# A change to a kernel

A Trainium2 kernel in raw Bass. Each change is traced through the code before it is run; then its result is given, and at the end why.

## The inputs

The reference program's inputs, by name, type and shape:

~~~text
x: float32 [4, 256, 256]
fside_BxSxS_0: float32 [4, 256, 256]
cond_512: float32 [4, 64]
L0_cond_w: float32 [256]
L0_cond_u: float32 [256]
L0_ffn_weight1: bfloat16 [704, 256]
L0_ffn_weight2: bfloat16 [704, 256]
L0_ffn_weight3: bfloat16 [256, 704]
L1_cond_w: float32 [256]
L1_cond_u: float32 [256]
L1_ffn_router_w: float32 [256, 8]
L1_ffn_gate_w: float32 [8, 256, 256]
L1_ffn_up_w: float32 [8, 256, 256]
L1_ffn_down_w: float32 [8, 256, 256]
L1_ffn_shared_gate_w: float32 [256, 256]
L1_ffn_shared_up_w: float32 [256, 256]
L1_ffn_shared_down_w: float32 [256, 256]
L2_cond_w: float32 [256]
L2_cond_u: float32 [256]
L2_ffn_w_gate: float32 [1024, 256]
L2_ffn_w_up: float32 [1024, 256]
L2_ffn_w_down: float32 [256, 1024]
L2_ffn_ln_weight: float32 [1024]
L3_cond_w: float32 [256]
L3_cond_u: float32 [256]
L3_ffn_ln1_w: float32 [256]
L3_ffn_ln2_w: float32 [256]
L3_ffn_wq: float32 [256, 2048]
L3_ffn_wk: float32 [256, 2048]
L3_ffn_wv: float32 [256, 2048]
L3_ffn_wo: float32 [2048, 256]
L3_ffn_gate_w: float32 [16, 256]
L3_ffn_eg_w: float32 [16, 176, 256]
L3_ffn_eu_w: float32 [16, 176, 256]
L3_ffn_ed_w: float32 [16, 256, 176]
L3_ffn_sg_w: float32 [352, 256]
L3_ffn_su_w: float32 [352, 256]
L3_ffn_sd_w: float32 [256, 352]
~~~

## The kernel

This version passes the check below. Parts that the changes do not touch are left out, as marked.

~~~python
import math
import struct
from contextlib import ExitStack
import concourse.bass as bass
from concourse import mybir
F32 = mybir.dt.float32
F32R = mybir.dt.float32r
BF16 = mybir.dt.bfloat16
ALU = mybir.AluOpType
ACT = mybir.ActivationFunctionType
AX = mybir.AxisListType
P = 128
# ... lines 13 to 726 left out
def layer1(nc, k, io):
    NT = T // P
    done, k.numbers = k.numbers, []
    with ExitStack() as ctx:
# ... lines 731 to 759 left out
        which = sb("which1", [P, TILES1], F32)
# ... lines 761 to 850 left out
        def _(act):
# ... lines 852 to 869 left out
            def product(j):
                act.wait_ge(h_turned, j + 1)
                if j >= 2:
                    act.wait_ge(down, j - 1)
                act.activation(HF[:, j % 2], banks[3][:, 0:F1], ACT.Copy).then_inc(hf, 1)
# ... lines 875 to 880 left out
            for j in range(TILES1):
# ... lines 882 to 887 left out
                if j >= 1:
                    product(j - 1)
# ... lines 890 to 902 left out
            product(TILES1 - 1)
# ... lines 904 to 1081 left out
def layer2(nc, k, io):
    NT = T // P
    done, k.numbers = k.numbers, []
    with ExitStack() as ctx:
# ... lines 1086 to 1114 left out
        HT = sb("HT2", [P, 2, FF2], BF16)
        OT = sb("OT2", [P, 2, D], F32)
        cond = Cond("l2", sb, sem, residual=True, SG=S)
        (ln_in, made, turn, amx, sx, q32, qb, turnq, qt, gate_up, silu, hid, sq, lnd, hmx, post, root, hr, hq, turnh, ht,
         down, ot, turno) = [sem(n + "_2") for n in """ln_in made turn amx sx q32 qb turnq qt gate_up silu hid sq lnd hmx post
            root hr hq turnh ht down ot turno""".split()]
        token_banks = [(banks[0], banks[1]), (banks[5], banks[7])]
        def turnh_bank(u):
            return half_banks[5] if u < LATE2 else half_banks[u % 2]
        def down_bank(u):
            return (banks[7] if u < LATE2 else banks[2 + u % 2])[:, 0:D]
        LATE2 = NT - EARLY2
        parts = [slice(0, EARLY2), slice(EARLY2, NT)]
        def tokens(n):
            return slice(n * HALF2, (n + 1) * HALF2)
        k.clear(done)
        k.given_back = made
        k.cond3 = Cond("l3", sb, sem, residual=True)
        k.turno2 = turno
        def sync(sp):
            sp.dma_start(LNW[:], io["l2_ln"].to_broadcast([P, FF2])).then_inc(ln_in, 16)
        def gpsimd(pool):
            pool.memset(EPS[:], 1e-6).then_inc(made, 1)
            pool.wait_ge(ln_in, 16)
            for t in range(NT):
                pool.wait_ge(sq, t + 1)
                pool.tensor_tensor(H[:, t], H[:, t], LNW[:], ALU.mult).then_inc(lnd, 1)
        def scalar(act):
            cond_scalar(act, k, cond)
            def turned_back(n):
                act.wait_ge(turnq, n + 1)
                act.activation(QT[:, n].rearrange("p h t -> p (h t)"), half_banks[4 + 2 * n], ACT.Copy).then_inc(qt, 1)
            def gates(t):
                for nh in range(2):
                    q = 2 * t + nh
                    act.wait_ge(gate_up, q + 1)
                    if q >= 2:
                        act.wait_ge(hid, q - 1)
                    act.activation(S[:, nh], banks[2 * nh][:], ACT.Silu, scale=KG[:, t:t + 1]).then_inc(silu, 1)
            def squares(t):
                act.wait_ge(hid, 2 * t + 2)
                if t >= 1:
                    act.wait_ge(sq, t)
                act.activation(SQ[:], H[:, t], ACT.Square, accum_out=ss[:, t:t + 1]).then_inc(sq, 1)
            def roots(n):
                act.wait_ge(made, 1)
                act.wait_ge(sq, parts[n].stop)
                act.activation(rt[:, parts[n]], ss[:, parts[n]], ACT.Sqrt, bias=EPS[:], scale=1.0 / FF2).then_inc(root, 1)
            def product_turned(u):
                act.wait_ge(turnh, u + 1)
                if u >= 2:
                    act.wait_ge(down, u - 1)
                act.activation(HT[:, u % 2], turnh_bank(u), ACT.Copy).then_inc(ht, 1)
            def out(u):
                act.wait_ge(down, u + 1)
                act.wait_ge(turno, u - 1)
                act.wait_ge(post, 6 * (1 + u // EARLY2))
                act.activation(OT[:, u % 2], down_bank(u), ACT.Copy, scale=i2[:, u:u + 1]).then_inc(ot, 1)
            turned_back(0)
            act.wait_ge(sx, 5)
            gates(0)
            turned_back(1)
            for t in range(1, EARLY2):
                if t == HALF2:
                    act.wait_ge(sx, 10)
                gates(t)
                squares(t - 1)
            squares(EARLY2 - 1)
            roots(0)
            for u in range(LATE2):
                t = EARLY2 + u
                gates(t)
# ... lines 1187 to 1195 stand in the diff
            rest = PIECES[FIRST_PIECE2:]
            for n in range(2):
                half = tokens(n)
                for b in range(2):
                    at = HALF2 * n + 2 * b
                    v.wait_ge(turn, 2 * n + b + 1)
                    v.tensor_reduce(AM[:, at:at + 2], token_banks[n][b][:].rearrange("p (t d) -> p t d", d=D), AX.X,
                                    ALU.max, apply_absolute_value=True).then_inc(amx, 1)
                v.wait_ge(amx, 2 * n + 2)
                v.tensor_scalar(AM[:, half], AM[:, half], 1e-5, None, ALU.max).then_inc(sx, 1)
                v.wait_ge(sx, 5 * n + 1)
                v.reciprocal(AR[:, half], AM[:, half]).then_inc(sx, 1)
                v.wait_ge(sx, 5 * n + 2)
                v.tensor_scalar(SX[:, half], AR[:, half], 127.0, None, ALU.mult).then_inc(sx, 1)
                v.wait_ge(sx, 5 * n + 3)
                for i in range(HALF2):
                    t = n * HALF2 + i
                    v.tensor_scalar(Q32[:, n, i * D:(i + 1) * D], token_banks[n][i // 2][:, (i % 2) * D:(i % 2 + 1) * D],
                                    SX[:, t:t + 1], ROUND, ALU.mult, ALU.add).then_inc(q32, 1)
                v.wait_ge(q32, (n + 1) * HALF2)
                v.tensor_scalar(QB[:, half].rearrange("p t d -> p (t d)"), Q32[:, n], ROUND + 127.0, ROUND, ALU.min,
                                ALU.subtract).then_inc(qb, 1)
                v.tensor_scalar(KG[:, half], AM[:, half], KW[:, 0:1], 1.0 / 127.0, ALU.mult, ALU.mult).then_inc(sx, 1)
                v.tensor_scalar(KU[:, half], AM[:, half], KW[:, 1:2], 1.0 / 127.0, ALU.mult, ALU.mult).then_inc(sx, 1)
            def maxima(t):
                v.wait_ge(lnd, t + 1)
                v.tensor_reduce(mx[:, t:t + 1], H[:, t], AX.X, ALU.max, apply_absolute_value=True).then_inc(hmx, 1)
            def hidden(t):
                for nh in range(2):
                    q = 2 * t + nh
                    v.wait_ge(silu, q + 1)
                    v.scalar_tensor_tensor(H[:, t, nh * W:(nh + 1) * W], banks[2 * nh + 1][:], KU[:, t:t + 1],
                                           S[:, nh], ALU.mult, ALU.mult).then_inc(hid, 1)
            def factors(n):
                half = parts[n]
                v.wait_ge(root, n + 1)
                v.reciprocal(rstd[:, half], rt[:, half]).then_inc(post, 1)
                v.wait_ge(post, 6 * n + 1)
                v.wait_ge(hmx, parts[n].stop)
                v.tensor_tensor(m2[:, half], mx[:, half], rstd[:, half], ALU.mult).then_inc(post, 1)
                v.wait_ge(post, 6 * n + 2)
                v.tensor_scalar(m2[:, half], m2[:, half], 1e-5, None, ALU.max).then_inc(post, 1)
                v.wait_ge(post, 6 * n + 3)
                v.reciprocal(m2r[:, half], m2[:, half]).then_inc(post, 1)
                v.wait_ge(post, 6 * n + 4)
                v.scalar_tensor_tensor(s2[:, half], m2r[:, half], 127.0, rstd[:, half], ALU.mult, ALU.mult).then_inc(post, 1)
                v.tensor_scalar(i2[:, half], m2[:, half], KW[:, 2:3], 1.0 / 127.0, ALU.mult, ALU.mult).then_inc(post, 1)
                v.wait_ge(post, 6 * n + 6)
            def rounds(u):
                v.tensor_scalar(H[:, u], H[:, u], s2[:, u:u + 1], ROUND, ALU.mult, ALU.add).then_inc(hr, 1)
                v.wait_ge(hr, u + 1)
                if u >= 2:
                    v.wait_ge(turnh, u - 1)
                v.tensor_scalar(HQ[:, u % 2], H[:, u], ROUND + 127.0, ROUND, ALU.min, ALU.subtract).then_inc(hq, 1)
            def out(u):
                v.wait_ge(down, u + 1)
                v.tensor_scalar(OT[:, u % 2], down_bank(u), i2[:, u:u + 1], None, ALU.mult).then_inc(ot, 1)
            for t in range(EARLY2):
                hidden(t)
                if t >= 2:
                    maxima(t - 2)
            maxima(EARLY2 - 2)
            gain_pieces_done(v, k, rest[0:1])
            maxima(EARLY2 - 1)
            factors(0)
            for u in range(LATE2):
                rounds(u)
                hidden(EARLY2 + u)
            out(0)
            rounds(LATE2)
# ... lines 1266 to 1271 stand in the diff
        def tensor(pe):
            for n in range(2):
                pe.wait_ge(cond.xc, 2 * (n + 1))
                for i in range(HALF2):
                    t = n * HALF2 + i
                    for h in range(KD):
                        at = (i % 2) * D + h * P
                        mm = pe.transpose(token_banks[n][i // 2][:, at:at + P], k.XC[:, h, t * P:(t + 1) * P], k.IDF[:])
                    if i % 2:
                        mm.then_inc(turn, 1)
            def turn_back(n):
                pe.wait_ge(qb, n + 1)
                for h in range(KD):
                    for i in range(HALF2):
                        t = n * HALF2 + i
                        mm = pe.transpose(half_banks[4 + 2 * n][:, h * W + i * P:h * W + (i + 1) * P],
                                          QB[:, t, h * P:(h + 1) * P], k.IDB[:])
                mm.then_inc(turnq, 1)
            def gates(t):
                for nh in range(2):
                    q = 2 * t + nh
                    if q >= 2:
                        pe.wait_ge(hid, q - 1)
                    for o in range(2):
                        for h in range(KD):
                            mm = pe.matmul(banks[2 * nh + o][:], QT[:, t // HALF2, h, (t % HALF2) * P:(t % HALF2 + 1) * P],
                                           WT[:, o, h * FF2 + nh * W:h * FF2 + (nh + 1) * W],
                                           start=(h == 0), stop=(h == KD - 1))
                    mm.then_inc(gate_up, 1)
            def turn_hidden(u):
                pe.wait_ge(hq, u + 1)
                if u == 1:
                    pe.wait_ge(ht, 1)
                if u >= LATE2 + 2:
                    pe.wait_ge(ht, u - 1)
                if u == LATE2:
                    pe.wait_ge(hid, 2 * NT)
                for c in range(CHUNKS2):
                    mm = pe.transpose(turnh_bank(u)[:, c * P:(c + 1) * P], HQ[:, u % 2, c * P:(c + 1) * P], k.IDB[:])
                mm.then_inc(turnh, 1)
            def product(u):
                pe.wait_ge(ht, u + 1)
                if u == 1:
                    pe.wait_ge(ot, 1)
                if u >= LATE2 + 2:
                    pe.wait_ge(ot, u - 1)
                for c in range(CHUNKS2):
                    mm = pe.matmul(down_bank(u), HT[:, u % 2, c * P:(c + 1) * P], WT[:, 2, c * D:(c + 1) * D],
                                   start=(c == 0), stop=(c == CHUNKS2 - 1))
                mm.then_inc(down, 1)
            def back(u):
                pe.wait_ge(ot, u + 1)
                for h in range(KD):
                    mm = pe.transpose(banks[4 + 2 * h + u // HALF2][:, (u % HALF2) * P:(u % HALF2 + 1) * P],
                                      OT[:, u % 2, h * P:(h + 1) * P], k.IDF[:])
                mm.then_inc(turno, 1)
            turn_back(0)
            pe.wait_ge(qt, 1)
            gates(0)
            turn_back(1)
            for t in range(1, EARLY2):
                if t == HALF2:
                    pe.wait_ge(qt, 2)
                gates(t)
            for u in range(LATE2):
                gates(EARLY2 + u)
                turn_hidden(u)
            for u in range(LATE2):
# ... lines 1340 to 1348 stand in the diff
            return turn_hidden, product, back
        return sync, gpsimd, scalar, vector, tensor
HEADS, HD = 16, 128
GROUPS = HEADS // 2
GCOL = 512
BEYOND3 = 7168
EPS3 = 1e-6
class NormTiles:
    def __init__(self, sb):
        self.XH = sb("XH3", [P, KD, T], F32R)
        self.XL = sb("XL3", [P, KD, T], F32R)
        self.HN = sb("HN3", [P, KD, T], F32)
        self.SQ = sb("SQ3", [P, KD, T], F32)
        self.LN = sb("LN3", [P, 2, KD], F32)
        self.ms, self.rt, self.rstd = [sb(n + "3", [P, T // P], F32) for n in ("ms", "rt", "rstd")]
class Norm:
    def __init__(self, name, sem, k, tiles, col, sum_banks, spread_banks):
        self.k, self.t, self.col, self.sum_banks, self.spread_banks = k, tiles, col, sum_banks, spread_banks
        self.sq, self.sums, self.mean, self.root, self.rec, self.spread, self.xn, self.xh, self.xl = [
            sem(f"{n}_{name}") for n in "sq sums mean root rec spread xn xh xl".split()]
    def squares(self, act, n):
        for j in ORDER[2 * n:2 * n + 2]:
            act.activation(chunk(self.t.SQ[:], j), chunk(self.k.XC[:], j), ACT.Square).then_inc(self.sq, 1)
    def add_up(self, pe, n):
        pe.wait_ge(self.sq, 2 * n + 2)
        for t in range(4):
            at = (4 * n + t) * P
            for h in range(KD):
                mm = pe.matmul(self.sum_banks[n][:, t:t + 1], self.t.SQ[:, h, at:at + P], self.k.ONES[:, 0:1],
                               start=(h == 0), stop=(h == KD - 1))
        mm.then_inc(self.sums, 1)
    def means(self, v, n):
        t = slice(4 * n, 4 * n + 4)
        v.wait_ge(self.sums, n + 1)
        v.tensor_scalar(self.t.ms[:, t], self.sum_banks[n][:, 0:4], 1.0 / D, EPS3, ALU.mult, ALU.add).then_inc(self.mean, 1)
    def roots(self, act, n):
        t = slice(4 * n, 4 * n + 4)
        act.wait_ge(self.mean, n + 1)
        act.activation(self.t.rt[:, t], self.t.ms[:, t], ACT.Sqrt).then_inc(self.root, 1)
    def factors(self, v, n):
        t = slice(4 * n, 4 * n + 4)
        v.wait_ge(self.root, n + 1)
        v.reciprocal(self.t.rstd[:, t], self.t.rt[:, t]).then_inc(self.rec, 1)
    def spread_out(self, pe, n):
        pe.wait_ge(self.rec, n + 1)
        for t in range(4):
            mm = pe.matmul(self.spread_banks[n][:, t * P:(t + 1) * P],
                           self.t.rstd[:, 4 * n + t:4 * n + t + 1].to_broadcast([P, P]), self.k.IDF[:], start=True,
                           stop=True)
        mm.then_inc(self.spread, 1)
    def normalise(self, v, n):
        v.wait_ge(self.spread, n + 1)
        for j in ORDER[2 * n:2 * n + 2]:
            v.scalar_tensor_tensor(chunk(self.t.HN[:], j), chunk(self.k.XC[:], j),
                                   self.t.LN[:, self.col, j // 2:j // 2 + 1], self.spread_banks[n][:], ALU.mult,
                                   ALU.mult).then_inc(self.xn, 1)
    def high(self, act, n):
        for i in (2 * n, 2 * n + 1):
            act.wait_ge(self.xn, i + 1)
            j = ORDER[i]
            act.activation(chunk(self.t.XH[:], j), chunk(self.t.HN[:], j), ACT.Copy).then_inc(self.xh, 1)
    def low(self, v, n):
        for i in (2 * n, 2 * n + 1):
            v.wait_ge(self.xh, i + 1)
            j = ORDER[i]
            v.tensor_tensor(chunk(self.t.XL[:], j), chunk(self.t.HN[:], j), chunk(self.t.XH[:], j).bitcast(F32),
                            ALU.subtract).then_inc(self.xl, 1)
HALVES = [(g, h) for g in range(GROUPS - 2) for h in range(2)] + [(g, h) for h in range(2)
                                                                   for g in (GROUPS - 2, GROUPS - 1)]
NHALF = len(HALVES)
PLAN = "H0 S0 S1 H1 O0 N0 O1 S2 D0 H2 T0 N1 S3 N2 D1 T1 N3 D2 A0 T2 A1 T3 D3 A2 D4 A3 D5 H3".split()
PLANS = {0: "K0 S0 S1 D0 H0 N0 S2 H1 T0 N1 D1 T1 S3 N2 D2 A0 H2 T2 N3 D3 A1 T3 A2 D4 A3 D5 H3".split(),
         NHALF - 2: """H0 S0 S1 O0 N0 O1 S2 D0 Q0 H1 T0 N1 S3 N2 D1 M0 T1 N3 D2 A0 R0 T2 A1 T3 D3 A2 H2 D4 A3 D5""".split(),
# ... lines 1422 to 1469 left out
        which, lo = divmod(at, TAIL3)
# ... lines 1471 to 1484 left out
class Packed:
# ... lines 1486 to 1539 left out
        for at, n, pair, which in parts:
# ... lines 1541 to 1551 left out
    def split_high(self, act, i, part):
        act.wait_ge(self.raw_in[i % self.SLOTS], self.raw_count[i])
        if i >= self.SLOTS:
            act.wait_ge(self.down, LAST3[i - self.SLOTS] + 1)
        else:
            act.wait_ge(*self.slot_free[i])
        c = slice(part * GC3, (part + 1) * GC3)
        slot = i % self.SLOTS
        act.activation(self.WH[slot][:, c], self.RAW[slot][:, c], ACT.Copy).then_inc(self.w_high, 1)
# ... lines 1561 to 1595 left out
    def product(self, v, q):
        rows = STEPS3[q][3]
        v.wait_ge(self.silu, q + 1)
        v.wait_ge(self.upped, q + 1)
        if q >= 2:
            v.wait_ge(self.h_high, q - 1)
            v.wait_ge(self.h_low, q - 1)
        v.tensor_tensor(self.H[0:rows, q % 2], self.S[0:rows, q % 2], self.B[0:rows, q % 2],
                        ALU.mult).then_inc(self.hidden, 1)
# ... lines 1605 to 1640 left out
def layer3(nc, k, io, ahead):
    scale = float(HD) ** -0.5
    with ExitStack() as ctx:
# ... lines 1644 to 1648 left out
        NT = T // P
# ... lines 1650 to 1673 left out
        norm = Norm("l3a", sem, k, tiles, 0, (banks[4], banks[5]), (banks[6], banks[7]))
# ... lines 1675 to 1713 left out
        block = ctx.enter_context(nc.Block())
        @block.sync
        def _(sp):
            ahead_sync(sp)
            sp.wait_ge(k.given_back, 1)
            sp.dma_start(RAW[0][:], io["l3_attn"][0]).then_inc(raw_in[0], 16)
            sp.wait_ge(cond.xc, 2)
            sp.dma_start(tiles.LN[:], io["l3_ln"]).then_inc(ln_in, 16)
            sp.wait_ge(cond.xc, NCH)
            sp.dma_start(RAW[1][:], io["l3_attn"][1]).then_inc(raw_in[1], 16)
            for g in range(2, GROUPS):
                sp.wait_ge(w_low, 4 * (g - 1))
                sp.dma_start(RAW[g % 2][:], io["l3_attn"][g]).then_inc(raw_in[g % 2], 16)
            sp.dma_start(RW[:], io["l3_router"]).then_inc(r_in, 16)
            sp.dma_start(routed_d[EXPERTS3:].rearrange("o (a b) -> (o a) b", b=P), k.ONES[0:T // P]).then_inc(sent, 16)
            ex.load_raw(sp, 0)
            ex.load_raw(sp, 1)
            for n in range(2):
                sp.wait_ge(rows, n + 1)
                half = slice(n * W, (n + 1) * W)
                sp.dma_start(routed_d[0:EXPERTS3, half], ROWW[:, half]).then_inc(sent, 16)
                sp.wait_ge(sent, 32 + 16 * n)
                ex.load_tw(sp, 1, half)
                if n == 0:
                    ex.load_raw(sp, 2)
            ex.load_rest(sp)
            for n, j in enumerate(ORDER):
                sp.wait_ge(summed, n + 1)
                sp.dma_start(io["out"][:, j * W:(j + 1) * W], chunk(k.X[:], j)).then_inc(stored, 16)
            sp.wait_ge(stored, 16 * NCH)
        def split_low(eng, g, m):
            eng.wait_ge(w_high, 4 * g + m + 1)
            c = slice(m * GCOL, (m + 1) * GCOL)
            eng.tensor_tensor(WL[g % 2][:, c], RAW[g % 2][:, c], WH[g % 2][:, c].bitcast(F32),
                               ALU.subtract).then_inc(w_low, 1)
        @block.gpsimd
        def _(pool):
            ahead_gpsimd(pool)
            pool.wait_ge(cond.xc, 2)
            pool.memset(MASK[:], 0.0).then_inc(mask, 1)
            pool.wait_ge(mask, 1)
            pool.affine_select(out=MASK[:], in_=MASK[:], compare_op=ALU.is_ge, fill=NEG,
                               base=P, pattern=[[-1, 2 * P]], channel_multiplier=1).then_inc(mask, 1)
            pool.wait_ge(w_low, 4)
            for kind, n, at in all_steps():
                if kind == "H":
                    split_low(pool, at, n)
                    if (n, at) == (0, 1):
                        pool.memset(ex.TW[:, 0], 1.0).then_inc(ex.tw_one, 1)
                if kind == "E":
                    ex.split_low(pool, at, n)
            ex.gpsimd(pool)
        def split_high(act, g, m):
            act.wait_ge(raw_in[g % 2], 16 * (g // 2 + 1))
            if g >= 2:
                before = HALVES.index((g - 2, 1))
                if m < 3:
                    act.wait_ge(proj, 6 * (before + 1))
                else:
                    act.wait_ge(wo, 2 * (before + 1))
            c = slice(m * GCOL, (m + 1) * GCOL)
            act.activation(WH[g % 2][:, c], RAW[g % 2][:, c], ACT.Copy).then_inc(w_high, 1)
        @block.scalar
        def _(act):
            def evacuated(i, c):
                if c % 2 == 0:
                    evacuate(act, i, c, lambda out, in_: act.activation(out, in_, ACT.Copy))
            def exps(n):
                act.wait_ge(rt, ROUTE * n + 2)
                t = slice(4 * n, 4 * n + 4)
                act.activation(PR[:, t], LG[:, t], ACT.Exp).then_inc(ex_, 1)
            def row_weights(n):
# ... lines 1786 to 1806 stand in the diff
                act.wait_ge(cond.res, n + 1)
                sigmoid(act, k, cond, n)
            evacuated(0, 0)
            act.wait_ge(cond.xc, NCH)
            norm.squares(act, 1)
            evacuated(0, 2)
            norm.roots(act, 1)
            evacuated(0, 4)
            norm.high(act, 1)
            for kind, n, at in all_steps()[6:]:
                s = n % 2
                q = 4 * at + n
                if kind == "C":
                    evacuated(at, n)
                if kind == "H":
                    split_high(act, at, n)
                if kind == "E":
                    ex.split_high(act, at, n)
                if kind == "S":
                    act.wait_ge(negmax, q + 1)
                    for i, (a, b) in enumerate(((0, P), (P, 3 * P))):
                        act.activation(EX[:, s, a:b], EX[:, s, a:b], ACT.Exp, bias=nm[:, s, i:i + 1],
                                       scale=scale, accum_out=rs[:, s, i:i + 1]).then_inc(expd, 1)
                if kind == "T":
                    act.wait_ge(turned, q + 1)
                    if q >= 2:
                        act.wait_ge(av, q - 1)
                    act.activation(PT[:, s], banks[4 + s][:, 0:3 * P], ACT.Copy).then_inc(pt, 1)
                if kind == "A":
                    act.wait_ge(av, q + 1)
                    if at >= 2:
                        act.wait_ge(wo, 2 * (at - 1))
                    c = (at % 2) * W + s * SEQ
                    act.activation(AH[:, n // 2, c:c + SEQ], banks[6 + s][:, 0:SEQ], ACT.Copy).then_inc(ah, 1)
                if kind == "Q":
                    act.wait_ge(added, 2 * (NHALF - 2))
                    normb.squares(act, 0)
                if kind == "R":
                    normb.roots(act, 0)
                if kind == "X":
                    act.wait_ge(proj, 6 * (NHALF - 2))
                    normb.high(act, 0)
                if kind == "L":
                    exps(0)
                if kind == "Z":
                    row_weights(0)
                if kind == "V":
                    ex.silu_of(act, n)
                if kind == "G":
                    act.wait_ge(scores, 4 * NHALF)
                    ex.high(act, n)
            ex.high(act, 1)
            act.wait_ge(added, 2 * NHALF)
            normb.squares(act, 1)
            normb.roots(act, 1)
            for q in range(2, len(STEPS3)):
                if q == 5:
                    row_weights(1)
                ex.silu_of(act, q)
                if q == 2:
                    normb.high(act, 1)
                    ex.high(act, 2)
                if q == 3:
                    exps(1)
                    ex.high(act, 3)
                if q >= 5:
                    ex.high(act, q - 1)
                if q in SPLIT3:
                    ex.split_high(act, *SPLIT3[q])
            ex.high(act, len(STEPS3) - 1)
        @block.vector
        def _(v):
            rounds = ahead_vector(v)
            def evacuated(i, c):
                if c % 2 == 1:
                    evacuate(v, i, c, lambda out, in_: v.tensor_copy(out, in_))
            def residual(n):
                j = ORDER[n]
                v.wait_ge(k.turno2, 4 + 4 * (n // 2))
                v.tensor_tensor(chunk(k.X[:], j), chunk(k.X[:], j), banks[4 + j][:], ALU.add).then_inc(cond.res, 1)
            def with_gain(n):
                v.wait_ge(cond.sig, n + 1)
                v.wait_ge(k.g_done, LAYERS * NCH - 1 + n // 3)
                conditioned(v, k, cond, 1, n)
# ... lines 1891 to 1906 stand in the diff
            norm.low(v, 0)
            split_low(v, 0, 3)
            last_gain.reciprocal_of(0)
            residual(2)
            residual(3)
            last_gain.reciprocal_of(1)
            last_gain.quotient()
            with_gain(2)
            with_gain(3)
            evacuated(0, 1)
            evacuated(0, 3)
            norm.means(v, 1)
            norm.factors(v, 1)
            norm.normalise(v, 1)
            evacuated(0, 5)
            v.wait_ge(mask, 2)
            def each(t):
                return t.rearrange("p (t o) -> p t o", o=1).to_broadcast([P, 4, EXPERTS3])
            def logits_read(n):
                at, t = ROUTE * n, slice(4 * n, 4 * n + 4)
                lg = ROUTE_BANK[n][:, 0:4 * EXPERTS3].rearrange("p (t e) -> p t e", e=EXPERTS3)
                v.wait_ge(logits, n + 1)
                v.tensor_reduce(neg[:, t], lg, AX.X, ALU.max).then_inc(rt, 1)
                v.wait_ge(rt, at + 1)
                v.tensor_tensor(LG[:, t], lg, each(neg[:, t]), ALU.subtract).then_inc(rt, 1)
            def routed(n):
                at, t = ROUTE * n, slice(4 * n, 4 * n + 4)
                v.wait_ge(ex_, n + 1)
                v.tensor_reduce(tot[:, t], PR[:, t], AX.X, ALU.add).then_inc(rt, 1)
                v.wait_ge(rt, at + 3)
                v.reciprocal(tot[:, t], tot[:, t]).then_inc(rt, 1)
                v.wait_ge(rt, at + 4)
                v.tensor_tensor(PR[:, t], PR[:, t], each(tot[:, t]), ALU.mult).then_inc(rt, 1)
                v.wait_ge(rt, at + 5)
                for i in range(4 * n, 4 * n + 4):
                    v.max(TOP[:, i], PR[:, i]).then_inc(rt, 1)
                v.wait_ge(rt, at + 9)
                v.memset(TOP[:, t, TOP3:], -1.0).then_inc(rt, 1)
                v.wait_ge(rt, at + 10)
                for i in range(4 * n, 4 * n + 4):
                    v.match_replace(REP[:, i], TOP[:, i], PR[:, i], -1.0).then_inc(rt, 1)
                v.wait_ge(rt, at + 14)
                v.scalar_tensor_tensor(CW[:, t], REP[:, t], 0.0, PR[:, t], ALU.is_lt, ALU.mult).then_inc(rt, 1)
                v.wait_ge(rt, at + 15)
                v.tensor_reduce(tot[:, t], CW[:, t], AX.X, ALU.add).then_inc(rt, 1)
                v.wait_ge(rt, at + 16)
                v.reciprocal(tot[:, t], tot[:, t]).then_inc(rt, 1)
                v.wait_ge(rt, at + 17)
                v.tensor_tensor(CW[:, t], CW[:, t], each(tot[:, t]), ALU.mult).then_inc(rt, 1)
            for kind, n, at in all_steps()[6:]:
                s = n % 2
                q = 4 * at + n
                if kind == "C":
                    evacuated(at, n)
                if kind == "S":
                    v.wait_ge(scores, q + 1)
                    if q >= 2:
                        v.wait_ge(normed, 2 * (q - 1))
                    for i, (a, b) in enumerate(((0, P), (P, 3 * P))):
                        v.tensor_tensor_reduce(EX[:, s, a:b], banks[2 + s][:, a:b], MASK[:, 2 * P - (b - a):],
                                               1.0, NEG, ALU.add, ALU.max,
                                               accum_out=mx[:, s, i:i + 1]).then_inc(rowmax, 1)
                    v.wait_ge(rowmax, 2 * (q + 1))
                    v.tensor_scalar(nm[:, s], mx[:, s], -scale, None, ALU.mult).then_inc(negmax, 1)
                if kind == "N":
                    v.wait_ge(expd, 2 * (q + 1))
                    v.reciprocal(rr[:, s], rs[:, s]).then_inc(recd, 1)
                    v.wait_ge(recd, q + 1)
                    if q >= 2:
                        v.wait_ge(turned, q - 1)
                    for i, (a, b) in enumerate(((0, P), (P, 3 * P))):
                        v.tensor_scalar(PN[:, s, a:b], EX[:, s, a:b], rr[:, s, i:i + 1], None,
# ... lines 1979 to 1993 left out
                if kind == "K" and at == 0:
                    norm.low(v, 1)
# ... lines 1996 to 2004 left out
                if kind == "V":
                    ex.weigh(v, n)
                    ex.product(v, n)
# ... lines 2008 to 2011 left out
            ex.product(v, 2)
# ... lines 2013 to 2015 left out
            ex.product(v, 3)
# ... lines 2017 to 2020 left out
            for q in range(4, len(STEPS3)):
                ex.weigh(v, q)
                if q >= 5:
                    ex.product(v, q - 1)
                if q in OWN3:
                    own(OWN3.index(q))
            ex.product(v, len(STEPS3) - 1)
            v.wait_ge(owned, NCH)
            for n, j in enumerate(ORDER):
                v.wait_ge(ex.down, len(STEPS3) - 1 + n // 2)
                v.tensor_tensor(chunk(k.X[:], j), chunk(k.X[:], j), banks[4 + j][:], ALU.add).then_inc(summed, 1)
        @block.tensor
        def _(pe):
            turn_hidden, product, back = ahead_tensor(pe)
            def bank_free(key):
                if USED_BEFORE.get(key) is None:
                    return
                kind, n, i = USED_BEFORE[key]
                if kind == "C":
                    pe.wait_ge(evac[n % 2], 3 * i + n // 2 + 1)
                elif kind == "O":
                    pe.wait_ge(added, 2 * i + n + 1)
                elif kind == "M":
                    pe.wait_ge(normb.mean, 1)
                elif kind == "X":
                    pe.wait_ge(normb.xn, 2)
                elif kind == "L":
                    pe.wait_ge(rt, 2)
            def project(i, c):
                g, half = HALVES[i]
                slot = g % 2
                if c == 0 and half == 0:
                    pe.wait_ge(w_low, 4 * g + 3)
                if c == 0 and i < 2:
                    pe.wait_ge(norm.xl, 2 * (i + 1))
                bank_free(("C", c, i))
                out = banks[c % 2]
                passes = [(h, x, w) for h in range(KD) for x, w in ((XH, WH), (XL, WH), (XH, WL))]
                if c in (2, 3):
                    for a in range(2):
                        t = 4 * half + 2 * (c - 2) + a
                        for p, (h, x, w) in enumerate(passes):
                            at = 2 * GCOL + h * 2 * HD
                            mm = pe.matmul(out[:, a * 2 * HD:(a + 1) * 2 * HD], x[:, h, t * P:(t + 1) * P],
                                           w[slot][:, at:at + 2 * HD], start=(p == 0), stop=(p == len(passes) - 1))
                else:
                    for p, (h, x, w) in enumerate(passes):
                        at = (c % 4) * GCOL + (h * 2 + c // 4) * HD
                        mm = pe.matmul(out[:], w[slot][:, at:at + HD], x[:, h, half * W:(half + 1) * W],
                                       start=(p == 0), stop=(p == len(passes) - 1))
                mm.then_inc(proj, 1)
            def output(i, m, bank, last=False):
                g, half = HALVES[i]
                if half == 0:
                    pe.wait_ge(w_low, 4 * (g + 1))
                pe.wait_ge(al, 4 * (i + 1))
                if not last:
                    bank_free(("O", m, i))
                for head in range(2):
                    for p, (w, x) in enumerate(((WH, AH), (WH, AL), (WL, AH))):
                        at = 3 * GCOL + head * D + m * P
                        mm = pe.matmul(bank[:], w[g % 2][:, at:at + P], x[:, head, here(i)],
                                       start=(head == 0 and p == 0), stop=(head == 1 and p == 2))
                mm.then_inc(wo, 1)
            def logits_of(n):
                pe.wait_ge(normb.xn, 2 * (n + 1))
                pe.wait_ge(r_in, 16)
                for t in range(4):
                    at = (4 * n + t) * P
                    for h in range(KD):
                        mm = pe.matmul(ROUTE_BANK[n][:, t * EXPERTS3:(t + 1) * EXPERTS3], HN[:, h, at:at + P],
                                       RW[:, h], start=(h == 0), stop=(h == KD - 1))
                mm.then_inc(logits, 1)
            def turn_weights(n):
                pe.wait_ge(rt, ROUTE * (n + 1))
# ... lines 2096 to 2112 stand in the diff
            for c in range(4):
                project(0, c)
            norm.add_up(pe, 1)
            project(0, 4)
            norm.spread_out(pe, 1)
            project(0, 5)
            for kind, n, at in all_steps()[6:]:
                s = n % 2
                q = 4 * at + n
                if kind == "C":
                    project(at, n)
                if kind == "S":
                    for bank in range(2):
                        pe.wait_ge(evac[bank], 3 * at + (1 if n < 2 else 3))
                    if q >= 2:
                        pe.wait_ge(rowmax, 2 * (q - 1))
                    c = (at % 2) * W + s * SEQ
                    out = banks[2 + s]
                    pe.matmul(out[:, 0:P], Q[:, n // 2, c:c + P], K[:, n // 2, c:c + P], start=True, stop=True)
                    pe.matmul(out[:, P:3 * P], Q[:, n // 2, c + P:c + SEQ], K[:, n // 2, c:c + SEQ],
                              start=True, stop=True).then_inc(scores, 1)
                if kind == "T":
                    pe.wait_ge(normed, 2 * (q + 1))
                    if q >= 2:
                        pe.wait_ge(pt, q - 1)
                    for i in range(3):
                        mm = pe.transpose(banks[4 + s][:, i * P:(i + 1) * P], PN[:, s, i * P:(i + 1) * P], k.IDF[:])
                    mm.then_inc(turned, 1)
                if kind == "A":
                    pe.wait_ge(pt, q + 1)
                    pe.wait_ge(evac[s], 3 * at + 2)
                    if q >= 2:
                        pe.wait_ge(al, q - 1)
                    out = banks[6 + s]
                    t, d = 4 * (at % 2) + 2 * s, slice(n // 2 * HD, (n // 2 + 1) * HD)
                    pe.matmul(out[:, 0:SEQ], V[:, t, d], PT[:, s, 0:SEQ], start=True, stop=False)
                    pe.matmul(out[:, P:SEQ], V[:, t + 1, d], PT[:, s, SEQ:3 * P],
                              start=False, stop=True).then_inc(av, 1)
                if kind == "O":
                    output(at, n, banks[n])
                if kind == "W":
                    output(at, n, banks[5 + 2 * n], last=True)
                if kind == "M":
                    bank_free((kind, n, at))
                    normb.add_up(pe, 0)
                if kind == "X":
                    bank_free((kind, n, at))
                    normb.spread_out(pe, 0)
                if kind == "L":
                    bank_free((kind, n, at))
                    logits_of(0)
                if kind == "Z":
                    pe.wait_ge(pt, 4 * NHALF - 1)
                    turn_weights(0)
                if kind == "U" and n == 0:
                    pe.wait_ge(rt, 2)
                    pe.wait_ge(added, 2 * (NHALF - 1))
                    ex.up_pair(pe, 0)
                if kind == "U" and n == 1:
                    pe.wait_ge(rowmax, 8 * NHALF)
                    ex.up_pair(pe, 1)
            pe.wait_ge(rows, 1)
            ex.down_pair(pe, 0)
            ex.down_pair(pe, 1)
            normb.add_up(pe, 1)
            ex.up_pair(pe, 2)
            normb.spread_out(pe, 1)
            ex.up_pair(pe, 3)
            pe.wait_ge(normb.mean, 2)
            logits_of(1)
            ex.down_pair(pe, 2)
            pe.wait_ge(normb.xl, 4)
# ... lines 2185 to 2270 left out
~~~

## The check

Each version is built for the chip and then run in the instruction-level simulator with its race detector on. The run must end, and the outputs must be finite and agree with the reference within bounds. A version can fail by a data race, a semaphore race, a deadlock, NaN or inf, wrong values, a read of memory that it has not written, or a refusal by the build. The simulator fills memory that was never written with NaN and refuses most reads of bytes that still belong to an earlier tile. The race detector takes semaphore waits and drains, with what follows from them, as order. Queue order serves between TensorE's matmuls and transposes, except in the row-tile case below; on another engine it does not order a compute instruction's write after an earlier compute instruction's read, whatever the distance. It also counts as data races, when nothing orders them, two engines on one PSUM bank and 32-partition quadrant, reads included; two matmuls from different row tiles of one tiling mode into one bank and quadrant; and two Pool instructions in which different Q7 cores both read or both write the same 16 partitions, the cores being counted from each operand's start partition. A wait on an engine's compute instruction covers its earlier compute instructions. Most reads of SBUF or PSUM bytes last written under another tensor's name are refused, padding included.

## Change 1, to the kernel above

~~~diff
--- before.py
+++ after.py
@@ -1187,9 +1187,7 @@
                 product_turned(u)
                 squares(t)
             roots(1)
-            for u in (LATE2, LATE2 + 1):
-                product_turned(u)
-                out(u)
+            product_turned(2)
             return product_turned, out
         def vector(v):
             cond_vector(v, k, cond, 0, [banks[4 + j] for j in range(NCH)])
@@ -1266,6 +1264,7 @@
             maxima(EARLY2)
             out(1)
             rounds(LATE2 + 1)
+            rounds(LATE2 + 2)
             maxima(EARLY2 + 1)
             factors(1)
             return rounds
@@ -1340,9 +1339,10 @@
                 product(u)
             turn_hidden(LATE2)
             back(0)
-            turn_hidden(LATE2 + 1)
             product(LATE2)
             back(1)
+            turn_hidden(LATE2 + 1)
+            turn_hidden(LATE2 + 2)
             product(LATE2 + 1)
             back(2)
             back(3)
@@ -1786,21 +1786,26 @@
                 act.wait_ge(cw_turned, n + 1)
                 act.activation(ROWW[:, n * W:(n + 1) * W], TURN_BANK[n][0:EXPERTS3], ACT.Copy).then_inc(rows, 1)
             product_turned, out = ahead_scalar(act)
-            for m in range(4):
-                split_high(act, 0, m)
+            split_high(act, 0, 0)
+            split_high(act, 0, 1)
+            out(2)
+            product_turned(3)
+            split_high(act, 0, 2)
+            product_turned(4)
+            out(3)
+            split_high(act, 0, 3)
+            out(4)
             for n in range(2):
                 act.wait_ge(cond.res, n + 1)
                 sigmoid(act, k, cond, n)
-            product_turned(4)
+            product_turned(5)
             act.wait_ge(cond.xc, 2)
             norm.squares(act, 0)
-            out(4)
             norm.roots(act, 0)
-            product_turned(5)
             product_turned(6)
+            product_turned(7)
             out(5)
             norm.high(act, 0)
-            product_turned(7)
             out(6)
             out(7)
             for n in (2, 3):
@@ -1891,16 +1896,15 @@
             last_gain = GainVector(v, k, LAYERS * NCH - 1)
             residual(0)
             residual(1)
-            rounds(4)
+            rounds(5)
             split_low(v, 0, 0)
+            rounds(6)
             with_gain(0)
             with_gain(1)
-            rounds(5)
-            rounds(6)
+            rounds(7)
             norm.means(v, 0)
             split_low(v, 0, 1)
             norm.factors(v, 0)
-            rounds(7)
             v.wait_ge(ln_in, 16)
             norm.normalise(v, 0)
             split_low(v, 0, 2)
@@ -2096,17 +2100,16 @@
                 for t in range(4):
                     mm = pe.transpose(TURN_BANK[n][0:EXPERTS3, t * P:(t + 1) * P], CW[:, 4 * n + t], k.IDF[:])
                 mm.then_inc(cw_turned, 1)
-            turn_hidden(4)
             product(4)
-            norm.add_up(pe, 0)
             turn_hidden(5)
-            norm.spread_out(pe, 0)
+            back(4)
             turn_hidden(6)
             product(5)
-            back(4)
             turn_hidden(7)
+            norm.add_up(pe, 0)
+            back(5)
+            norm.spread_out(pe, 0)
             product(6)
-            back(5)
             product(7)
             back(6)
             back(7)
~~~

### Trace

1. The hunks in diff order.
 - Layer 2 scalar: the pairs `product_turned(u)`, `out(u)` for LATE2 and LATE2+1 become only `product_turned(2)`. This touches HT, OT, `ht`, `ot`.
 - Layer 2 vector: `rounds(LATE2 + 2)` is added after `rounds(LATE2 + 1)`. This touches H, HQ, `hr`, `hq`.
 - Layer 2 tensor: `turn_hidden(LATE2 + 1)` moves behind `product(LATE2)` and `back(1)`, and `turn_hidden(LATE2 + 2)` is added. This touches banks 0 to 4 and 6, `turnh`, `down`, `turno`.
 - Layer 3 scalar: `out(2)`, `product_turned(3)`, `product_turned(4)`, `out(3)`, `out(4)` go among the four `split_high` calls, and 5, 6, 7 are re-placed.
 - Layer 3 vector: rounds 5, 6, 7 each move earlier and `rounds(4)` leaves.
 - Layer 3 tensor: `turn_hidden(4)` leaves, and backs 4, 5, `norm.add_up` and `norm.spread_out` are reordered.

2. Constants. The old loop ran LATE2 and LATE2+1, and layer 3 went on at 4, so LATE2 = 2, EARLY2 = 6, NT = 8. Every u from 0 to 7 still occurs once. Vector does `rounds` 0 to 4 in layer 2 and 5 to 7 in layer 3. Scalar does `product_turned` 0, 1, 2, then 3 to 7. `out` is 0 and 1 on vector, 2 to 7 on scalar. Tensor does `turn_hidden` 0 to 4, then 5 to 7, products 0 to 3, then 4 to 7, and backs 0 to 3, then 4 to 7.

3. `rounds(4)`: does it overwrite HQ[0] too early? It waits `turnh` >= 3, so `turn_hidden(2)` has read HQ[0]. That transpose needs `hq` >= 3 and `hid` >= 16, both given before. H[:,4] was read by `maxima(4)`, and `factors(0)` waits `hmx` >= 6. s2[4] lies in parts[0], closed by `v.wait_ge(post, 6 * n + 6)`. `rounds(5)` waits `turnh` >= 4, `rounds(6)` >= 5, `rounds(7)` >= 6. s2[6] and s2[7] come from `factors(1)`, already waited for through `post` 12. Closed.

4. Banks and HT. `turn_hidden(4)` writes bank 0 after `ht` >= 3, so `product_turned(2)` has read it. `turn_hidden(3)` is the first such use of bank 1, after `hid` 16 was met by `turn_hidden(2)`. `product_turned(3)` writes HT[1] after `down` >= 2 and `product_turned(4)` writes HT[0] after `down` >= 3. `product(4)` rewrites bank 2 after `ot` >= 3. The count of `ot` at `back(1)` is sound only if `ot` counts in order of u.

5. `ot` is incremented by two engines: vector in `out(0)` and `out(1)`, scalar from `out(2)` on. Is `out(1)` always before `out(2)`? Scalar `out(2)` waits `down` >= 3, `turno` >= 1 and `post` >= 6. `turno` 1 is `back(0)`, which waited only `ot` >= 1. `post` 6 is `factors(0)`, ahead of `out(0)` and `out(1)` on vector. `down` 3 is `product(2)`.

6. Old tensor order: `turn_hidden(2)`, `back(0)`, `turn_hidden(3)`, `product(2)`, `back(1)`. `turn_hidden(3)` waits `hq` >= 4, which is `rounds(3)`, issued on vector after `out(1)`. A wait on an engine's compute instruction covers its earlier compute instructions, so `product(2)`, and with it `out(2)`, followed `out(1)`.

7. New tensor order: `product(0)`, `product(1)`, `turn_hidden(2)`, `back(0)`, `product(2)`, `back(1)`, `turn_hidden(3)`. `turn_hidden(2)` waits `hq` >= 3, which is `rounds(2)`. Vector order is `out(0)`, `rounds(2)`, `maxima(6)`, `out(1)`, `rounds(3)`, so `rounds(2)` stands before `out(1)`. `product(2)` waits `ht` >= 3, from `product_turned(2)`, which waits `turnh` >= 3 and `down` >= 1. None of these needs `out(1)`.

8. Does something on scalar restore the order? Between `product_turned(2)` and `out(2)` stand `split_high(act, 0, 0)` and `(0, 1)`, whose wait is `raw_in[0]` >= 16. That DMA waits `k.given_back` 1, which is `made`, from a Pool memset. `roots(1)` waits `sq` 8, resting on `hid` 16, met before `out(0)`. Nothing covers `out(1)`. The Trainium architecture page says each engine has its own instruction stream and that they synchronise only through semaphores, so vector's `out(1)` may still be waiting in `maxima(6)` for `lnd` >= 7, or running, when scalar's `out(2)` increments.

9. Consequence at `back(1)`: it waits `ot` >= 2. After `out(0)` has given 1, the second increment can be `out(1)` from vector or `out(2)` from scalar, since `out(2)` needs only `product(2)`, which stands ahead of `back(1)` on tensor. A wait that different increments can meet is a semaphore race. If `out(2)` meets it, `back(1)` also reads OT[1] without order after its write; that data race follows from the ambiguous count.

10. Deadlock in the rest? `out(2)` frees `back(2)`. `turn_hidden(3)` and `turn_hidden(4)` feed `product_turned(3)` and `product_turned(4)`. `product(3)` needs `ht` 4, and `out(3)` needs `down` 4 and `turno` 2. `out(4)` needs `product(4)` with `ht` 5 and `ot` 3, before scalar waits `cond.res`. `residual(0)` needs `turno` 4, which is `back(3)` with `ot` 4. No cycle.

11. Later part: `turn_hidden(6)` needs `hq` 7 and `ht` 5. `product(5)` needs `product_turned(5)`, which waits `turnh` 6. `turn_hidden(7)` needs `rounds(7)`, which waits `turnh` 6. `add_up(0)` needs the squares, issued after `product_turned(5)` and `cond.xc` 2. `roots(0)` follows `add_up(0)`. `product_turned(7)` waits `down` 6, from `product(5)`. `out(5)` frees `back(5)`, then `spread_out(0)`, then `high(0)`. `out(6)` needs `product(6)`, behind the spread. It ends.

12. `add_up(0)` writes bank 4, last read by a residual. It waits `sq` >= 2, which follows `cond.xc` 2 and so residuals 0 and 1 on vector. Whether those two cover banks 4 and 6 rests on ORDER, which is left out, but back(0) to back(3) fill exactly these banks and `residual(0)` waits for those four. No new fault is shown here.

13. Weighing. Operands and sizes are all old ones, so the build has no new reason to refuse. The certain fault is the lost order between `out(1)` and `out(2)` on the shared `ot`, which the old `hq` >= 4 ahead of `product(2)` supplied. It is met at `back(1)`, before the layer 3 changes matter. The forecast is a semaphore race on `ot`, with the OT[1] data race as the lesser alternative report.

Verdict before the run: it fails with a semaphore race (chance of passing: 6 in 100).

### Result

The version failed with a semaphore race.

~~~text
SemaphoreRace: Activation (I-3147) increments semaphore 140:ot_2 from 2 to 3 and is not ordered after PE (I-6486)'s wait for it >= 2, which can be met by DVE (I-4575) (incremented it to 2) and also by this update: on hardware the wait may pass after either.
~~~

## Trying a fix

Steps 7 to 9 found this: Activation I-3147 is `out(2)`, raising 140:ot_2 from 2 to 3; DVE I-4575 is `out(1)`; PE I-6486 is the `back(1)` wait. The repair makes `out(2)` wait for `ot` 2, keeping the new tensor order.

~~~diff
--- before.py
+++ after.py
@@ -1169,4 +1169,6 @@
                 act.wait_ge(down, u + 1)
                 act.wait_ge(turno, u - 1)
+                if u == 2:
+                    act.wait_ge(ot, 2)
                 act.wait_ge(post, 6 * (1 + u // EARLY2))
                 act.activation(OT[:, u % 2], down_bank(u), ACT.Copy, scale=i2[:, u:u + 1]).then_inc(ot, 1)
~~~

Only vector's `out(0)` and `out(1)` can meet the new wait, so scalar's increment follows both increments that `back(1)` counts. `out(1)` needs `down` 2 and `maxima(6)`, whose square scalar has already issued, so no cycle appears. Later `out` calls stay in scalar order. The bank, HQ, HT and OT counts hold on the printed lines. The remaining risk is a second fault in left-out lines or memory placement. Chance of passing: 88 in 100.

The patched version passed the check.

The run confirms that the wait for `ot` 2 orders scalar's `out(2)` behind both increments counted by `back(1)`, and that no hidden fault shows in the check; the patched version was not run on a chip. The patch cures the fault and keeps the new tensor order. It gives up the overlap of `out(2)` with vector's `out(1)`. A wait for `hq` 4 ahead of `product(LATE2)` would order them too.

## Why change 1 failed

The rule behind the message: an increment that a wait for at least a count does not count, but that can also meet it, must be ordered after that wait, or after the increments that it counted. Before the change, `turn_hidden(LATE2 + 1)` waited `hq` >= 4 ahead of `product(LATE2)`, and so put `out(2)` behind `out(1)`. By the Trainium architecture page, engines synchronise only through semaphores, so on a chip `back(1)` could transpose `OT[:, 1]` before `out(1)` has written it (not run).

The trace in hindsight. The decisive work is in steps 5 to 8, which hold: the two producers of `ot`, the old cover through `hq` >= 4, and its loss. Step 9 names the wait that the message reports and the two increments that can meet it. The message's step from 2 to 3 shows that in the simulated run vector's increment came first.

The second fault of step 9, `back(1)` reading `OT[:, 1]` without order, has the same cause. The patched version does not have it: `out(2)` cannot raise `ot` before `out(1)` has, so a count of 2 always includes `out(1)`.

Step 12 rested on `ORDER`, which is left out. The patched version keeps the order examined in steps 10 to 12, with one more wait on scalar, so its pass settles the deadlock and bank doubts for the check only.

To carry over. When an instruction that carries a wait is moved later on its queue, check what that wait had ordered for the instructions behind it, above all where two engines increment one semaphore and a count is meant to name one of them.
